# A change to a kernel

A Trainium2 kernel in Tile. Each change is traced through the code before it is run; then its result is given, and at the end why.

## The inputs

From the reference program:

~~~python
kernel_name = 'mk_macaron_d1_jaxref_r4_a65c74'
~~~

The reference program's inputs, by name, type and shape:

~~~text
L0_attn_x: float32 [8, 1024, 256]
L0_attn_gamma_h: float32 [256]
L0_attn_wq_h: float32 [256, 512]
L0_attn_wkv_h: float32 [256, 1024]
L0_attn_wo_h: float32 [512, 256]
L0_attn_ln_g: float32 [256]
L0_attn_ln_b: float32 [256]
L0_attn_wqkv_l: float32 [256, 1536]
L0_attn_wo_l: float32 [512, 256]
L0_attn_rt_q: float32 [256]
L0_attn_rt_kv: float32 [256]
L0_ffn_router_w: float32 [256, 8]
L0_ffn_router_b: float32 [8]
L0_ffn_W1: float32 [8, 256, 128]
L0_ffn_b1: float32 [8, 128]
L0_ffn_W2: float32 [8, 128, 256]
L0_ffn_b2: float32 [8, 256]
~~~

## The kernel

This version passes the check below. Parts that the changes do not touch are left out, as marked.

~~~python
from contextlib import ExitStack
import concourse.bass as bass
import concourse.tile as tile
from concourse import mybir
from concourse.bass import ts
from concourse.masks import make_identity
from concourse._compat import with_exitstack
F32 = mybir.dt.float32
F32R = mybir.dt.float32r
BF16 = mybir.dt.bfloat16
I32 = mybir.dt.int32
AF = mybir.ActivationFunctionType
ALU = mybir.AluOpType
AX = mybir.AxisListType
PSUM = bass.MemoryType.PSUM
DRAM = bass.MemoryType.DRAM
SP = mybir.EngineType.SP
SYNC = mybir.DependencyInfo(mybir.DependencyClass.Sync, mybir.DependencyReason.DATA)
P = 128
B, N, D = 8, 1024, 256
NT = N // P
KD = D // P
E, FE = 8, 128
H, DH, W = 8, 64, 64
INNER = H * DH
NP_ = H // 2
NSEL = 256
HALF = 512
NB = 2 * NT + E - 1
EPS = 1e-5
NEG = -3.0e38
@with_exitstack
def macaron(
    ctx: ExitStack,
    tc: tile.TileContext,
# ... lines 36 to 51 left out
):
    nc = tc.nc
    ve, ac, po, pe = nc.vector, nc.scalar, nc.gpsimd, nc.tensor
    cons = ctx.enter_context(tc.tile_pool(name="cons", bufs=1))
    dram = ctx.enter_context(tc.tile_pool(name="dram", bufs=1, space=DRAM))
    def const(shape, name, dt=F32):
        return cons.tile(shape, dt, tag=name, name=name)
    def load(pool, src, name):
        t = pool.tile(list(src.shape), F32, tag=name, name=name)
        nc.scalar.dma_start(out=t, in_=src)
        return t
# ... lines 63 to 65 left out
    ident = const([P, P], "ident")
# ... lines 67 to 69 left out
    before = const([P, P], "before", BF16)
# ... lines 71 to 75 left out
    after = const([P, P], "after", BF16)
# ... lines 77 to 88 left out
    )
    def iota(shape, name, pattern, base, chan, dt=F32):
        t = const(shape, name, dt)
        po.iota(
            t, pattern=pattern, base=base, channel_multiplier=chan,
            allow_small_or_imprecise_dtypes=True,
        )
        return t
# ... lines 97 to 105 left out
    x1d = [dram.tile([N, D + 1], F32, tag=f"x1d{b}", name=f"x1d{b}") for b in range(B)]
    hrd = [dram.tile([N, D], F32, tag=f"hrd{b}", name=f"hrd{b}") for b in range(B)]
    xg = [dram.tile([NB * P, D], F32, tag=f"xg{i}", name=f"xg{i}") for i in range(2)]
    yg = [dram.tile([NB * P, D], F32, tag=f"yg{i}", name=f"yg{i}") for i in range(2)]
    b2hl = const([2 * E, D], "b2hl", F32R)
    mv2 = const([P, B, NT, 2], "mv2")
    rs2 = const([P, B, NT], "rs2")
    def split(dst_hi, dst_lo, src):
        ve.tensor_copy(dst_hi, src)
        ve.tensor_tensor(dst_lo, src, dst_hi, op=ALU.subtract)
    with tc.tile_pool(name="init", bufs=1) as ip:
        zero = ip.tile([P, 4, D], F32, tag="zero", name="zero")
        po.memset(zero, 0.0)
        for g in xg:
            for b in range(0, NB, 4):
                n = min(4, NB - b)
                nc.sync.dma_start(
                    out=g[b * P : (b + n) * P, :].rearrange("(t p) d -> p t d", p=P),
                    in_=zero[:, :n, :],
                )
        b2_sb = ip.tile([2 * E, D], F32, tag="b2_sb", name="b2_sb")
        for i in range(2):
            nc.scalar.dma_start(out=b2_sb[i * E : (i + 1) * E, :], in_=b2)
        b2h = ip.tile([2 * E, D], F32R, tag="b2h", name="b2h")
        b2l = ip.tile([2 * E, D], F32R, tag="b2l", name="b2l")
        split(b2h, b2l, b2_sb)
        nc.sync.dma_start(out=b2hl.bitcast(F32)[:E, :], in_=b2h.bitcast(F32)[:E, :])
        nc.sync.dma_start(out=b2hl.bitcast(F32)[E:, :], in_=b2l.bitcast(F32)[E:, :])
    def stats(pool, src, mv, rstd, n):
        st = pool.tile([P, NT, 6], F32, tag="st", name=f"st_{n}", bufs=2)
        vs = pool.tile([P, NT], F32, tag="vs", name=f"vs_{n}", bufs=2)
        for t in range(NT):
            ve.bn_stats(st[:, t, :], src[:, t, :])
            ve.bn_aggr(mv[:, t, :], st[:, t, :])
        ve.tensor_scalar_add(vs, mv[:, :, 1], EPS)
        po.tensor_tensor(rstd, vs, mhalf, op=ALU.pow)
    def normalise(dst, src, mv, rstd, t):
        ve.tensor_scalar(
            dst, src, mv[:, t, 0:1], rstd[:, t : t + 1], op0=ALU.subtract, op1=ALU.mult
        )
    def small(pool, shape, name, n, dt=F32, bufs=1):
        return pool.tile(shape, dt, tag=name, name=f"{name}_{n}", bufs=bufs)
    def ffn(sp, pp, h, par, n):
        def bank(name):
            return pp.tile([P, HALF], F32, tag="f", name=f"{name}_{n}")
        mv = small(sp, [P, NT, 2], "mv", n, bufs=2)
        rstd = small(sp, [P, NT], "rstd", n, bufs=2)
        stats(sp, h, mv, rstd, n)
        y = small(sp, [P, NT, D], "y", n)
        for t in range(NT):
            normalise(y[:, t, :], h[:, t, :], mv, rstd, t)
        lg = small(sp, [P, NT, E], "lg", n)
        for hf in range(2):
            yT = small(sp, [P, KD, HALF], "yT", f"{n}_{hf}")
            for k in range(KD):
                pt = bank(f"pt{hf}{k}")
                for i in range(4):
                    pe.transpose(pt[:, ts(i, P)], y[:, 4 * hf + i, ts(k, P)], ident)
                ac.copy(yT[:, k, :], pt)
            pl = bank(f"pl{hf}")
            for i in range(4):
                for k in range(KD):
# ... lines 168 to 176 left out
            )
        def over_e(a):
            return a.unsqueeze(2).to_broadcast([P, NT, E])
        oh = small(sp, [P, 2, NT, E], "oh", n)
# ... lines 181 to 190 left out
            ve.tensor_tensor(key, cur, over_e(top[:, k, :]), op=ALU.is_equal)
            ve.tensor_tensor(
                key, key, first.unsqueeze(1).to_broadcast([P, NT, E]), op=ALU.mult
            )
            ve.tensor_reduce(kmx, key, axis=AX.X, op=ALU.max)
            ve.tensor_tensor(oh[:, k], key, over_e(kmx), op=ALU.is_equal)
        gt = small(sp, [P, 2, NT], "gt", n)
        rr = small(sp, [P, NT], "rr", n)
        ve.tensor_tensor(rr, top[:, 1, :], top[:, 0, :], op=ALU.subtract)
        ac.activation(rr, rr, AF.Exp)
        den = small(sp, [P, NT], "den", n)
        ve.tensor_scalar(den, rr, 1.0, 2.0, op0=ALU.add, op1=ALU.mult)
        ve.reciprocal(gt[:, 0, :], den)
        ve.tensor_tensor(gt[:, 1, :], gt[:, 0, :], rr, op=ALU.mult)
        mask = small(sp, [P, NT, E], "mask", n, BF16)
        ve.tensor_tensor(mask, oh[:, 0], oh[:, 1], op=ALU.add)
        pc = bank("pc")[:, : (NT + 1) * E].rearrange("p (t e) -> p t e", e=E)
        pe.matmul(pc[:, :NT, :], before, mask, start=True, stop=False, skip_group_check=True)
        for t in range(NT):
            pe.matmul(
                pc[:, t + 1 :, :], ones,
                mask[:, t : t + 1, :].to_broadcast([P, NT - t, E]),
# ... lines 213 to 229 left out
            op0=ALU.mult, op1=ALU.add,
        )
        for k in range(2):
            ve.tensor_tensor(oh[:, k], oh[:, k], pos, op=ALU.mult)
        sl = small(sp, [P, 2, NT], "sl", n)
        ve.tensor_reduce(sl, oh, axis=AX.X, op=ALU.add)
        slot = small(sp, [P, 2, NT], "slot", n, I32, bufs=2)
        ve.tensor_copy(slot, sl)
        ve.tensor_tensor(nb, nb, off, op=ALU.add)
        ebc = small(sp, [1, NB, E], "ebc", n)
        ve.tensor_tensor(
            ebc, blk[0:1].unsqueeze(2).to_broadcast([1, NB, E]),
            nb[0:1].unsqueeze(1).to_broadcast([1, NB, E]), op=ALU.is_ge,
        )
        ebf = small(sp, [1, NB], "ebf", n)
        ve.tensor_reduce(ebf, ebc, axis=AX.X, op=ALU.add)
        eb = small(sp, [1, NB], "eb", n, I32, bufs=2)
        ve.tensor_scalar_min(eb, ebf, float(E - 1))
        ends = small(sp, [P, 2, 2, E], "ends", n)
        for i in range(2):
# ... lines 250 to 260 left out
        hotb = small(sp, [2 * E, NB], "hotb", n, F32R, bufs=2)
        ve.scalar_tensor_tensor(
            hotb, blk[: 2 * E], col[:, 0:1], hotf, op0=ALU.is_ge, op1=ALU.mult
        )
        scat = []
        for t in range(NT):
            for k in range(2):
                i = po.indirect_dma_start(
                    out=xg[par][:, :],
                    out_offset=bass.IndirectOffsetOnAxis(ap=slot[:, k, t : t + 1], axis=0),
                    in_=y[:, t, :],
                    in_offset=None,
                ).ins
                if scat:
                    tc.declare_no_dep(i, group=f"scat_{n}", reason="slots are distinct")
                tc.add_to_no_dep_group(f"scat_{n}", i)
                scat.append(i)
        def weights(src, q0, nq, width):
            t = small(sp, [P, 4, KD * FE + 1], "rec", f"{n}_{q0}_{width}", bufs=3)
            for i in range(nq):
                e = nc.values_load(
                    eb[0:1, q0 + i : q0 + i + 1], engines=(SP,), min_val=0, max_val=E - 1,
                    skip_runtime_bounds_check_because="at most E - 1",
                )
                nc.sync.dma_start(
                    out=t[:, i, :width],
                    in_=src[bass.ds(e, 1)].rearrange("a p c -> p (a c)"),
                )
            return t
        def slots(d, q0, nq):
            return d[q0 * P : (q0 + nq) * P, :].rearrange("(t p) d -> p t d", p=P)
        act = small(sp, [P, NB, P], "act", n)
        for q0 in range(0, NB, 4):
            nq = min(4, NB - q0)
            xr = small(sp, [P, 4, D], "xr", f"{n}_{q0}", bufs=2)
            ld = nc.sync.dma_start(out=xr[:, :nq, :], in_=slots(xg[par], q0, nq)).ins
            for i in scat:
                tc.add_manual_dep(ld, i.name, SYNC, reason="rows in their slots")
            r1 = weights(wrec1, q0, nq, KD * FE + 1)
            ph = bank(f"ph{q0}").rearrange("p (i f) -> p i f", i=4)
            for i0 in range(0, nq, 2):
                ni = min(2, nq - i0)
                pt = bank(f"px{q0}{i0}").rearrange("p (i k s) -> p i k s", i=2, k=KD)
                xT = small(sp, [P, 2, KD, P], "xT", f"{n}_{q0}_{i0}", bufs=2)
                for i in range(ni):
                    for k in range(KD):
                        pe.transpose(pt[:, i, k, :], xr[:, i0 + i, ts(k, P)], ident)
                ac.copy(xT[:, :ni], pt[:, :ni])
                for i in range(ni):
                    for k in range(KD):
                        pe.matmul(
                            ph[:, i0 + i, :], r1[:, i0 + i, ts(k, FE)], xT[:, i, k, :],
                            start=(k == 0), stop=(k == KD - 1),
                        )
# ... lines 315 to 319 left out
        for q0 in range(0, NB, 4):
            nq = min(4, NB - q0)
            r2 = weights(wrec2, q0, nq, D)
            for i0 in range(0, nq, 2):
                ni = min(2, nq - i0)
                py = bank(f"py{q0}{i0}").rearrange("p (i d) -> p i d", i=2)
                for i in range(ni):
                    b = q0 + i0 + i
                    pe.matmul(
                        py[:, i, :], act[:, b, :], r2[:, i0 + i, :D], start=True, stop=False
                    )
                    pe.matmul(
                        py[:, i, :], hotb[:, b : b + 1].to_broadcast([2 * E, P]), b2hl,
                        start=False, stop=True,
                    )
                yr = small(sp, [P, 2, D], "yr", f"{n}_{q0}_{i0}", bufs=2)
                ac.copy(yr[:, :ni, :], py[:, :ni, :])
                nc.sync.dma_start(out=slots(yg[par], q0 + i0, ni), in_=yr[:, :ni, :])
        for t in range(NT):
            for k in range(2):
                r = small(sp, [P, D], "row", f"{n}_{t}_{k}", bufs=4)
                po.indirect_dma_start(
                    out=r,
                    out_offset=None,
                    in_=yg[par][:, :],
                    in_offset=bass.IndirectOffsetOnAxis(ap=slot[:, k, t : t + 1], axis=0),
                )
                ve.scalar_tensor_tensor(
                    h[:, t, :], r, gt[:, k, t : t + 1], h[:, t, :],
                    op0=ALU.mult, op1=ALU.add,
                )
    def softmax(sp, sim, width, a, n):
        m = sim.shape[1]
        nmax = small(sp, [P, 2], "nmax", n, bufs=3)[:, :m]
        ve.tensor_reduce(nmax, sim, axis=AX.X, op=ALU.max, negate=True)
        asum = small(sp, [P, 2], "asum", n, bufs=3)[:, :m]
        for i in range(m):
            ac.activation(
                a[:, i, :width], sim[:, i, :], AF.Exp, bias=nmax[:, i : i + 1],
                accum_out=asum[:, i : i + 1],
            )
        ve.reciprocal(asum, asum)
        po.tensor_tensor(
            a[:, :, :width], a[:, :, :width],
            asum.unsqueeze(2).to_broadcast([P, m, width]), op=ALU.mult,
        )
    def halves(dst_hi, dst_lo, src):
        ac.copy(dst_hi, src)
        ve.tensor_tensor(dst_lo, src, dst_hi, op=ALU.subtract)
    def fold(sp, dst, pav, width, n):
        tmp = small(sp, [DH, HALF], "tmp", n, bufs=2)
        ac.copy(tmp[:, :width], pav[DH:P, :width])
        ve.tensor_tensor(dst, pav[0:DH, :width], tmp[:, :width], op=ALU.add)
    def heavy(sp, pp, wts, sc, b):
        n = f"h{b}"
        wq_sb, wkv_sb, woh_sb, gam16 = wts
        def bank(name):
            return pp.tile([P, HALF], F32, tag="g", name=f"{name}_{n}")
        ps = bank("ps")
        pe.transpose(ps[: 2 * NT, :P], sc.rearrange("p r t -> p (r t)"), ident)
        scT = small(sp, [2 * NT, P], "scT", n)
        ac.copy(scT, ps[: 2 * NT, :P])
        sd = dram.tile([2 * NT, P], F32, tag="sd", name=f"sd_{n}", bufs=2)
        nc.sync.dma_start(out=sd, in_=scT)
        rows = small(sp, [P, 2, N], "rows", n)
        nc.sync.dma_start(
            out=rows.rearrange("p r i -> p (r i)"),
            in_=sd.rearrange("a b -> (a b)").partition_broadcast(P),
        )
        prk = bank("prk")[:, : 2 * NT].rearrange("p (r t) -> p r t", r=2)
        ve.memset(prk, 0.0)
        for r in range(2):
# ... lines 392 to 419 left out
        for r in range(2):
            for t in range(NT):
                hot = small(sp, [P, NSEL], "hot", f"{n}_{r}_{t}", BF16, bufs=3)
                ve.tensor_scalar(hot, iota_s, rank[:, r, t : t + 1], None, op0=ALU.is_equal)
                for jc in range(2):
                    pe.matmul(
                        pid[:, r, jc, :], hot[:, ts(jc, P)], tok[:, t, :],
                        start=False, stop=False, skip_group_check=True,
                    )
        idf = small(sp, [P, 2, 2], "idf", n)
        ve.tensor_reduce(idf, pid, axis=AX.X, op=ALU.add)
        idx = small(sp, [P, 2, 2], "idx", n, I32, bufs=2)
        ve.tensor_copy(idx, idf)
        zT = small(sp, [P, 2, KD, NSEL], "zT", n)
        for r in range(2):
            pz = bank(f"pz{r}").rearrange("p (k j) -> p k j", k=KD)
            for jc in range(2):
                xs = small(sp, [P, D + 1], "xs", f"{n}_{r}_{jc}", bufs=4)
                po.indirect_dma_start(
                    out=xs,
                    out_offset=None,
                    in_=x1d[b][:, :],
                    in_offset=bass.IndirectOffsetOnAxis(ap=idx[:, r, jc : jc + 1], axis=0),
                )
                xn = small(sp, [P, D], "xn", f"{n}_{r}_{jc}", bufs=2)
                ve.tensor_scalar_mul(xn, xs[:, :D], xs[:, D : D + 1])
                for k in range(KD):
                    pe.transpose(pz[:, k, ts(jc, P)], xn[:, ts(k, P)], ident)
            for k in range(KD):
                ve.tensor_scalar_mul(zT[:, r, k, :], pz[:, k, :], gam16[:, k : k + 1])
# ... lines 450 to 465 left out
        for jc in range(2):
            pv = bank(f"pv{jc}")
            for k in range(KD):
                pe.matmul(
                    pv, zT[:, 1, k, ts(jc, P)], wkv_sb[:, k, INNER:],
                    start=(k == 0), stop=(k == KD - 1),
                )
            halves(
                hv[:, jc, :, :DH], hv[:, jc, :, DH:], pv.rearrange("p (h d) -> p h d", h=H)
            )
        hoT = small(sp, [P, NP_, NSEL], "hoT", n)
        for p in range(NP_):
            for j in range(2):
                m = f"{n}_{p}_{j}"
                r = slice(j * DH, (j + 1) * DH)
                sim = pp.tile([P, 2, NSEL], F32, tag="sim", name=f"sim_{m}")
                for qt in range(2):
                    pe.matmul(
                        sim[:, qt, :], hq[r, p, ts(qt, P)], hk[r, p, :], start=True, stop=True
                    )
                a = small(sp, [P, 2, NSEL], "a", m, bufs=2)
                softmax(sp, sim, NSEL, a, m)
                pa = pp.tile([P, 2, NSEL], F32, tag="pa", name=f"pa_{m}")
                for kc in range(2):
                    for qt in range(2):
                        pe.transpose(pa[:, kc, ts(qt, P)], a[:, qt, ts(kc, P)], ident)
                ah = small(sp, [P, 2, NSEL], "ah", m, F32R, bufs=2)
                al = small(sp, [P, 2, NSEL], "al", m, F32R, bufs=2)
                halves(ah, al, pa)
                pav = bank(f"pav{p}{j}")[:, :NSEL]
                i = 0
                for kc in range(2):
                    for half in (ah, al):
                        pe.matmul(
                            pav, hv[:, kc, 2 * p + j, :], half[:, kc, :],
                            start=(i == 0), stop=(i == 3),
                        )
                        i += 1
                fold(sp, hoT[r, p, :], pav, NSEL, m)
        for qt in range(2):
            pho = bank(f"pho{qt}")
            for p in range(NP_):
                pe.matmul(
                    pho[:, :D], hoT[:, p, ts(qt, P)], woh_sb[:, p, :],
                    start=(p == 0), stop=(p == NP_ - 1),
                )
            ho = small(sp, [P, D], "ho", f"{n}_{qt}", bufs=2)
            ac.copy(ho, pho[:, :D])
            po.indirect_dma_start(
                out=hrd[b][:, :],
                out_offset=bass.IndirectOffsetOnAxis(ap=idx[:, 0, qt : qt + 1], axis=0),
                in_=ho,
                in_offset=None,
                compute_op=ALU.add,
            )
    def tiles(d):
        return d.rearrange("(t p) d -> p t d", p=P)
    def pass1(ctx):
        wp = ctx.enter_context(tc.tile_pool(name="w1", bufs=1))
        hp = ctx.enter_context(tc.tile_pool(name="h1", bufs=2))
        sp = ctx.enter_context(tc.tile_pool(name="s1", bufs=1))
        pf = ctx.enter_context(tc.tile_pool(name="pf1", bufs=2, space=PSUM))
        pp = ctx.enter_context(tc.tile_pool(name="pp1", bufs=2, space=PSUM))
        def load_h(b):
            h = hp.tile([P, NT, D], F32, tag="h", name=f"h{b}")
            nc.sync.dma_start(out=h, in_=tiles(x[b]))
            return h
        h_next = load_h(0)
        rt_sb = wp.tile([P, 2, D], F32, tag="rt_sb", name="rt_sb")
        nc.scalar.dma_start(out=rt_sb, in_=rt.partition_broadcast(P))
        gam16 = load(wp, gamma_h, "gam")
        ve.tensor_scalar_mul(gam16, gam16, D**0.5)
        wts = (load(wp, wq_h, "wq"), load(wp, wkv_h, "wkv"), load(wp, wo_h, "woh"), gam16)
        for b in range(B):
            h = h_next
            if b + 1 < B:
                h_next = load_h(b + 1)
            ffn(sp, pf, h, b % 2, f"f{b}")
            nc.sync.dma_start(out=tiles(hrd[b]), in_=h)
            mv = small(sp, [P, NT, 2], "mva", b, bufs=2)
            rstd = small(sp, [P, NT], "rsa", b, bufs=2)
            stats(sp, h, mv, rstd, f"a{b}")
            x1 = small(sp, [P, NT, D + 1], "x1", b)
            sc = small(sp, [P, 2, NT], "sc", b, bufs=2)
            for t in range(NT):
                normalise(x1[:, t, :D], h[:, t, :], mv, rstd, t)
                for r in range(2):
                    junk = small(sp, [P, D], "junk", f"{b}_{t}_{r}", bufs=2)
                    ve.scalar_tensor_tensor(
                        junk, x1[:, t, :D], 1.0, rt_sb[:, r, :],
                        op0=ALU.mult, op1=ALU.mult, accum_out=sc[:, r, t : t + 1],
                    )
            stats(sp, x1[:, :, :D], mv2[:, b], rs2[:, b], f"b{b}")
            n2 = small(sp, [P, NT], "n2", b)
            ve.tensor_tensor(n2, mv2[:, b, :, 0], mv2[:, b, :, 0], op=ALU.mult)
            ve.tensor_tensor(n2, n2, mv2[:, b, :, 1], op=ALU.add)
            ve.tensor_scalar(n2, n2, float(D), 1e-24, op0=ALU.mult, op1=ALU.max)
            po.tensor_tensor(x1[:, :, D], n2, mhalf, op=ALU.pow)
            nc.sync.dma_start(out=tiles(x1d[b]), in_=x1)
            heavy(sp, pp, wts, sc, b)
    def pass2(ctx):
        wp = ctx.enter_context(tc.tile_pool(name="w2", bufs=1))
        hp = ctx.enter_context(tc.tile_pool(name="h2", bufs=2))
        sp = ctx.enter_context(tc.tile_pool(name="s2", bufs=1))
        pf = ctx.enter_context(tc.tile_pool(name="pf2", bufs=2, space=PSUM))
        pp = ctx.enter_context(tc.tile_pool(name="pp2", bufs=2, space=PSUM))
        lng_sb = load(wp, ln_g, "lng_sb")
        lnb_sb = load(wp, ln_b, "lnb_sb")
        wol_sb = load(wp, wo_l, "wol_sb")
        wh = wp.tile([P, KD, 3 * INNER], F32R, tag="wh", name="wh")
        wl = wp.tile([P, KD, 3 * INNER], F32R, tag="wl", name="wl")
        for k in range(KD):
            for i in range(3):
                t = hp.tile([P, NT, D], F32, tag="h", name=f"wld{k}{i}")
                t = t.rearrange("p t d -> p (t d)")[:, :INNER]
                nc.scalar.dma_start(out=t, in_=wqkv_l[:, k, ts(i, INNER)])
                split(wh[:, k, ts(i, INNER)], wl[:, k, ts(i, INNER)], t)
        qd = wp.tile([P, 2 * NT, 2 * W], F32, tag="qd", name="qd")
        po.memset(qd, 0.0)
        NA = 4
        ab = [wp.tile([P, 512], F32, tag=f"ab{i}", name=f"ab{i}") for i in range(NA)]
        for a in ab:
            po.memset(a[:, 192:256], 0.0)
        NR = 4
        rh = wp.tile([P, NR, 4, 2 * W], F32R, tag="rh", name="rh")
        rl = wp.tile([P, NR, 4, 2 * W], F32R, tag="rl", name="rl")
        rhf = rh.rearrange("p c s q -> p (c s) q")
        rlf = rl.rearrange("p c s q -> p (c s) q")
        def bank(name):
            return pf.tile([P, HALF], F32, tag="f", name=name)
        for b in range(B):
            n = f"l{b}"
            xh = small(sp, [P, KD, N], "xh", n, F32R)
            xl = small(sp, [P, KD, N], "xl", n, F32R)
            for hf in range(2):
                pt = [bank(f"pt_{n}_{hf}_{k}") for k in range(KD)]
                for i in range(4):
                    t = 4 * hf + i
                    xt = small(sp, [P, D], "xt", f"{n}_{t}", bufs=3)
                    nc.sync.dma_start(out=xt, in_=x1d[b][ts(t, P), :D])
                    normalise(xt, xt, mv2[:, b], rs2[:, b], t)
                    for k in range(KD):
                        pe.transpose(pt[k][:, ts(i, P)], xt[:, ts(k, P)], ident)
                for k in range(KD):
                    xf = small(sp, [P, HALF], "xf", f"{n}_{hf}_{k}", bufs=2)
                    ac.activation(
                        xf, pt[k], AF.Identity, bias=lnb_sb[:, k : k + 1],
                        scale=lng_sb[:, k : k + 1],
                    )
                    split(xh[:, k, ts(hf, HALF)], xl[:, k, ts(hf, HALF)], xf)
            def project(pt, w0, wn, t0, tn, tokens_out):
                i = 0
                for k in range(KD):
                    for wx, xx in ((wh, xh), (wl, xh), (wh, xl)):
                        w_ = wx[:, k, w0 : w0 + wn]
                        x_ = xx[:, k, t0 : t0 + tn]
                        l, r = (x_, w_) if tokens_out else (w_, x_)
                        pe.matmul(pt, l, r, start=(i == 0), stop=(i == 3 * KD - 1))
                        i += 1
            loT = small(sp, [P, NP_, N], "loT", n)
            for p in range(NP_):
# ... lines 627 to 640 left out
                for hf in range(2):
# ... lines 642 to 646 left out
                    for j in range(2):
# ... lines 648 to 652 left out
                        )
                def scores(out, w, k0, kn):
                    pe.matmul(out, qd[:, w, :], kT[:, k0 : k0 + kn], start=True, stop=True)
                pav = {}
                def times_v(c):
                    for j in range(2):
                        for w0, wn in (
                            ((0, 3),) if c == 0 else
                            ((5, 3), (8, 1)) if c == 3 else
                            ((7, 1), (8, 3)) if c == 4 else
                            ((13, 3),) if c == 7 else ((2 * c - 1, 4),)
                        ):
                            hf = w0 // NT
                            opens = (c, w0) in ((0, 0), (3, 8))
                            closes = (c, w0) in ((4, 7), (7, 13))
                            if opens:
                                pav[j, hf] = pp.tile(
                                    [P, HALF], F32, tag="pav", name=f"pav_{n}_{p}_{j}_{hf}"
                                )
                            dst = pav[j, hf][:, (w0 - NT * hf) * W : (w0 - NT * hf + wn) * W]
                            s0 = w0 - (2 * c - 1)
                            for i, half in enumerate((rh, rl)):
                                pe.matmul(
                                    dst,
                                    v[:, c, 2 * (p % 2) + j, :],
                                    half[:, c % NR, s0 : s0 + wn, j * W : (j + 1) * W],
                                    start=(opens and i == 0),
                                    stop=(closes and i == 1),
                                    skip_group_check=True,
                                )
                            if closes:
                                fold(
                                    sp, loT[j * DH : (j + 1) * DH, p, ts(hf, HALF)],
                                    pav[j, hf], HALF, f"{n}_{p}_{j}_{hf}",
                                )
                def edge(w, c, slot):
                    m = f"{n}_{p}_e{w}"
                    sim = pp.tile([P, 1, P], F32, tag="sim", name=f"sim_{m}")
                    scores(sim[:, 0, :], w, c * P, P)
                    a = small(sp, [P, 1, P], "ae", m, bufs=2)
                    softmax(sp, sim, P, a, m)
                    pa = pp.tile([P, P], F32, tag="pa", name=f"pa_{m}")
                    pe.transpose(pa, a[:, 0, :], ident)
                    halves(rh[:, c % NR, slot, :], rl[:, c % NR, slot, :], pa)
                edge(0, 0, 1)
                for c in range(1, NT):
                    m = f"{n}_{p}_{c}"
                    sim = pp.tile([P, 2, 3 * W], F32, tag="sim", name=f"sim_{m}")
                    for i in range(2):
                        w = 2 * c - 1 + i
                        scores(sim[:, i, :], w, (w - 1) * W, 3 * W)
                    a = ab[(p * (NT - 1) + c - 1) % NA]
                    softmax(sp, sim, 3 * W, a.rearrange("p (i k) -> p i k", i=2), m)
                    pa = pp.tile([P, 4, P], F32, tag="pa", name=f"pa_{m}")
                    for i, k0 in enumerate((0, 3 * W, 2 * W, 5 * W)):
                        pe.transpose(pa[:, i, :], a[:, k0 : k0 + P], ident)
                    q = 4 * ((c - 1) % NR) + 2
                    if c % NR:
                        halves(rhf[:, q : q + 4, :], rlf[:, q : q + 4, :], pa)
                    else:
                        halves(rhf[:, q : q + 2, :], rlf[:, q : q + 2, :], pa[:, 0:2, :])
                        halves(rhf[:, 0:2, :], rlf[:, 0:2, :], pa[:, 2:4, :])
                    times_v(c - 1)
                edge(2 * NT - 1, NT - 1, 2)
                times_v(NT - 1)
            h = hp.tile([P, NT, D], F32, tag="h", name=f"g{b}")
            for t in range(NT):
                hr = small(sp, [P, D], "hr", f"{n}_{t}", bufs=3)
                nc.sync.dma_start(out=hr, in_=hrd[b][ts(t, P), :])
                pw = bank(f"pw_{n}_{t}")
                for p in range(NP_):
                    pe.matmul(
                        pw[:, :D], loT[:, p, ts(t, P)], wol_sb[:, p, :],
                        start=(p == 0), stop=(p == NP_ - 1),
                    )
                ve.tensor_tensor(h[:, t, :], pw[:, :D], hr, op=ALU.add)
            ffn(sp, pf, h, b % 2, f"g{b}")
            nc.sync.dma_start(out=tiles(out[b]), in_=h)
    for one_pass in (pass1, pass2):
        with ExitStack() as c:
            one_pass(c)
def kernel(**inputs):
    import numpy as np
    import concourse.bacc as bacc
    from concourse.bass_utils import run_bass_kernel_spmd
    def rows(a):
        a = np.asarray(a)
        return a.reshape(-1, P, a.shape[-1]).transpose(1, 0, 2)
    def column(a):
        return np.asarray(a).reshape(-1, P).T
    at = {k[len("L0_attn_") :]: v for k, v in inputs.items() if k.startswith("L0_attn_")}
    ff = {k[len("L0_ffn_") :]: v for k, v in inputs.items() if k.startswith("L0_ffn_")}
    w1 = np.asarray(ff["W1"]).reshape(E, KD, P, FE).transpose(0, 2, 1, 3)
# ... lines 746 to 766 left out
    for name, a in given.items():
        a = np.ascontiguousarray(a)
        arrays[f"in_{name}"] = a
        args.append(
            nc.dram_tensor(f"in_{name}", a.shape, mybir.dt.from_np(a.dtype), kind="ExternalInput").ap()
        )
    args.append(nc.dram_tensor("out_x", (B, N, D), F32, kind="ExternalOutput").ap())
    with tile.TileContext(nc) as tc:
        macaron(tc, *args)
    r = run_bass_kernel_spmd(nc, [arrays], core_ids=[0])
    return r.results[0]["out_x"]
~~~

## The check

Each version is built for the chip and then run in the instruction-level simulator with its race detector on. The run must end, and the outputs must be finite and agree with the reference within bounds. A version can fail by a data race, a semaphore race, a deadlock, NaN or inf, wrong values, a read of memory that it has not written, or a refusal by the build. The simulator fills memory that was never written with NaN and refuses most reads of bytes that still belong to an earlier tile. Tile gives a tile its slot at its first write; tiles of one tag take their slots in the order in which the code first writes them, while other ready work may be reordered; a deadlock over slots is found when the kernel is built.

## Change 1, to the kernel above

~~~diff
--- before.py
+++ after.py
@@ -131,9 +131,13 @@
         split(b2h, b2l, b2_sb)
         nc.sync.dma_start(out=b2hl.bitcast(F32)[:E, :], in_=b2h.bitcast(F32)[:E, :])
         nc.sync.dma_start(out=b2hl.bitcast(F32)[E:, :], in_=b2l.bitcast(F32)[E:, :])
-    def stats(pool, src, mv, rstd, n):
-        st = pool.tile([P, NT, 6], F32, tag="st", name=f"st_{n}", bufs=2)
-        vs = pool.tile([P, NT], F32, tag="vs", name=f"vs_{n}", bufs=2)
+    def small(pool, shape, name, n, dt=F32, bufs=1):
+        return pool.tile(shape, dt, tag=name, name=f"{name}_{n}", bufs=bufs)
+    def tiles(d):
+        return d.rearrange("(t p) d -> p t d", p=P)
+    def stats(pool, src, mv, rstd, kind, n):
+        st = small(pool, [P, NT, 6], f"st{kind}", n)
+        vs = small(pool, [P, NT], f"vs{kind}", n)
         for t in range(NT):
             ve.bn_stats(st[:, t, :], src[:, t, :])
             ve.bn_aggr(mv[:, t, :], st[:, t, :])
@@ -143,14 +147,12 @@
         ve.tensor_scalar(
             dst, src, mv[:, t, 0:1], rstd[:, t : t + 1], op0=ALU.subtract, op1=ALU.mult
         )
-    def small(pool, shape, name, n, dt=F32, bufs=1):
-        return pool.tile(shape, dt, tag=name, name=f"{name}_{n}", bufs=bufs)
-    def ffn(sp, pp, h, par, n):
+    def dispatch(sp, pp, h, par, n):
         def bank(name):
-            return pp.tile([P, HALF], F32, tag="f", name=f"{name}_{n}")
+            return pp.tile([P, HALF], F32, tag="r", name=f"{name}_{n}")
         mv = small(sp, [P, NT, 2], "mv", n, bufs=2)
         rstd = small(sp, [P, NT], "rstd", n, bufs=2)
-        stats(sp, h, mv, rstd, n)
+        stats(sp, h, mv, rstd, "f", n)
         y = small(sp, [P, NT, D], "y", n)
         for t in range(NT):
             normalise(y[:, t, :], h[:, t, :], mv, rstd, t)
@@ -194,7 +196,7 @@
             )
             ve.tensor_reduce(kmx, key, axis=AX.X, op=ALU.max)
             ve.tensor_tensor(oh[:, k], key, over_e(kmx), op=ALU.is_equal)
-        gt = small(sp, [P, 2, NT], "gt", n)
+        gt = small(sp, [P, 2, NT], "gt", n, bufs=3)
         rr = small(sp, [P, NT], "rr", n)
         ve.tensor_tensor(rr, top[:, 1, :], top[:, 0, :], op=ALU.subtract)
         ac.activation(rr, rr, AF.Exp)
@@ -233,7 +235,7 @@
             ve.tensor_tensor(oh[:, k], oh[:, k], pos, op=ALU.mult)
         sl = small(sp, [P, 2, NT], "sl", n)
         ve.tensor_reduce(sl, oh, axis=AX.X, op=ALU.add)
-        slot = small(sp, [P, 2, NT], "slot", n, I32, bufs=2)
+        slot = small(sp, [P, 2, NT], "slot", n, I32, bufs=3)
         ve.tensor_copy(slot, sl)
         ve.tensor_tensor(nb, nb, off, op=ALU.add)
         ebc = small(sp, [1, NB, E], "ebc", n)
@@ -275,6 +277,11 @@
                     tc.declare_no_dep(i, group=f"scat_{n}", reason="slots are distinct")
                 tc.add_to_no_dep_group(f"scat_{n}", i)
                 scat.append(i)
+        return dict(h=h, par=par, n=n, scat=scat, eb=eb, hotb=hotb, slot=slot, gt=gt)
+    def experts(sp, pp, f):
+        par, n, scat, eb, hotb = (f[k] for k in ("par", "n", "scat", "eb", "hotb"))
+        def bank(name):
+            return pp.tile([P, HALF], F32, tag="f", name=f"{name}_{n}")
         def weights(src, q0, nq, width):
             t = small(sp, [P, 4, KD * FE + 1], "rec", f"{n}_{q0}_{width}", bufs=3)
             for i in range(nq):
@@ -335,6 +342,8 @@
                 yr = small(sp, [P, 2, D], "yr", f"{n}_{q0}_{i0}", bufs=2)
                 ac.copy(yr[:, :ni, :], py[:, :ni, :])
                 nc.sync.dma_start(out=slots(yg[par], q0 + i0, ni), in_=yr[:, :ni, :])
+    def combine(sp, f):
+        h, par, n, slot, gt = (f[k] for k in ("h", "par", "n", "slot", "gt"))
         for t in range(NT):
             for k in range(2):
                 r = small(sp, [P, D], "row", f"{n}_{t}_{k}", bufs=4)
@@ -370,11 +379,10 @@
         tmp = small(sp, [DH, HALF], "tmp", n, bufs=2)
         ac.copy(tmp[:, :width], pav[DH:P, :width])
         ve.tensor_tensor(dst, pav[0:DH, :width], tmp[:, :width], op=ALU.add)
-    def heavy(sp, pp, wts, sc, b):
-        n = f"h{b}"
-        wq_sb, wkv_sb, woh_sb, gam16 = wts
+    def choose(sp, pp, sc, b):
+        n = f"c{b}"
         def bank(name):
-            return pp.tile([P, HALF], F32, tag="g", name=f"{name}_{n}")
+            return pp.tile([P, HALF], F32, tag="r", name=f"{name}_{n}")
         ps = bank("ps")
         pe.transpose(ps[: 2 * NT, :P], sc.rearrange("p r t -> p (r t)"), ident)
         scT = small(sp, [2 * NT, P], "scT", n)
@@ -430,6 +438,12 @@
         ve.tensor_reduce(idf, pid, axis=AX.X, op=ALU.add)
         idx = small(sp, [P, 2, 2], "idx", n, I32, bufs=2)
         ve.tensor_copy(idx, idf)
+        return idx
+    def heavy(sp, p1, p2, wts, idx, b):
+        n = f"h{b}"
+        wq_sb, wkv_sb, woh_sb, gam16 = wts
+        def bank(name):
+            return p2.tile([P, HALF], F32, tag="g", name=f"{name}_{n}")
         zT = small(sp, [P, 2, KD, NSEL], "zT", n)
         for r in range(2):
             pz = bank(f"pz{r}").rearrange("p (k j) -> p k j", k=KD)
@@ -478,14 +492,14 @@
             for j in range(2):
                 m = f"{n}_{p}_{j}"
                 r = slice(j * DH, (j + 1) * DH)
-                sim = pp.tile([P, 2, NSEL], F32, tag="sim", name=f"sim_{m}")
+                sim = p2.tile([P, 2, NSEL], F32, tag="sim", name=f"sim_{m}")
                 for qt in range(2):
                     pe.matmul(
                         sim[:, qt, :], hq[r, p, ts(qt, P)], hk[r, p, :], start=True, stop=True
                     )
                 a = small(sp, [P, 2, NSEL], "a", m, bufs=2)
                 softmax(sp, sim, NSEL, a, m)
-                pa = pp.tile([P, 2, NSEL], F32, tag="pa", name=f"pa_{m}")
+                pa = p1.tile([P, 2, NSEL], F32, tag="pa", name=f"pa_{m}")
                 for kc in range(2):
                     for qt in range(2):
                         pe.transpose(pa[:, kc, ts(qt, P)], a[:, qt, ts(kc, P)], ident)
@@ -518,33 +532,25 @@
                 in_offset=None,
                 compute_op=ALU.add,
             )
-    def tiles(d):
-        return d.rearrange("(t p) d -> p t d", p=P)
+    def pool(ctx, name, bufs=1, space=None):
+        kw = {} if space is None else {"space": space}
+        return ctx.enter_context(tc.tile_pool(name=name, bufs=bufs, **kw))
     def pass1(ctx):
-        wp = ctx.enter_context(tc.tile_pool(name="w1", bufs=1))
-        hp = ctx.enter_context(tc.tile_pool(name="h1", bufs=2))
-        sp = ctx.enter_context(tc.tile_pool(name="s1", bufs=1))
-        pf = ctx.enter_context(tc.tile_pool(name="pf1", bufs=2, space=PSUM))
-        pp = ctx.enter_context(tc.tile_pool(name="pp1", bufs=2, space=PSUM))
-        def load_h(b):
-            h = hp.tile([P, NT, D], F32, tag="h", name=f"h{b}")
-            nc.sync.dma_start(out=h, in_=tiles(x[b]))
-            return h
-        h_next = load_h(0)
+        wp = pool(ctx, "w1")
+        hp = pool(ctx, "h1", 4)
+        sp = pool(ctx, "s1")
+        p1 = pool(ctx, "pa1", 1, PSUM)
+        p2 = pool(ctx, "pb1", 2, PSUM)
         rt_sb = wp.tile([P, 2, D], F32, tag="rt_sb", name="rt_sb")
         nc.scalar.dma_start(out=rt_sb, in_=rt.partition_broadcast(P))
         gam16 = load(wp, gamma_h, "gam")
         ve.tensor_scalar_mul(gam16, gam16, D**0.5)
         wts = (load(wp, wq_h, "wq"), load(wp, wkv_h, "wkv"), load(wp, wo_h, "woh"), gam16)
-        for b in range(B):
-            h = h_next
-            if b + 1 < B:
-                h_next = load_h(b + 1)
-            ffn(sp, pf, h, b % 2, f"f{b}")
+        def norms(h, b):
             nc.sync.dma_start(out=tiles(hrd[b]), in_=h)
-            mv = small(sp, [P, NT, 2], "mva", b, bufs=2)
-            rstd = small(sp, [P, NT], "rsa", b, bufs=2)
-            stats(sp, h, mv, rstd, f"a{b}")
+            mv = small(sp, [P, NT, 2], "mva", b)
+            rstd = small(sp, [P, NT], "rsa", b)
+            stats(sp, h, mv, rstd, "a", b)
             x1 = small(sp, [P, NT, D + 1], "x1", b)
             sc = small(sp, [P, 2, NT], "sc", b, bufs=2)
             for t in range(NT):
@@ -555,20 +561,35 @@
                         junk, x1[:, t, :D], 1.0, rt_sb[:, r, :],
                         op0=ALU.mult, op1=ALU.mult, accum_out=sc[:, r, t : t + 1],
                     )
-            stats(sp, x1[:, :, :D], mv2[:, b], rs2[:, b], f"b{b}")
+            stats(sp, x1[:, :, :D], mv2[:, b], rs2[:, b], "b", b)
             n2 = small(sp, [P, NT], "n2", b)
             ve.tensor_tensor(n2, mv2[:, b, :, 0], mv2[:, b, :, 0], op=ALU.mult)
             ve.tensor_tensor(n2, n2, mv2[:, b, :, 1], op=ALU.add)
             ve.tensor_scalar(n2, n2, float(D), 1e-24, op0=ALU.mult, op1=ALU.max)
             po.tensor_tensor(x1[:, :, D], n2, mhalf, op=ALU.pow)
             nc.sync.dma_start(out=tiles(x1d[b]), in_=x1)
-            heavy(sp, pp, wts, sc, b)
+            return sc
+        f, sc, idx = {}, {}, {}
+        for i in range(B + 4):
+            if 0 <= i - 4 < B:
+                heavy(sp, p1, p2, wts, idx[i - 4], i - 4)
+            if 0 <= i - 3 < B:
+                idx[i - 3] = choose(sp, p1, sc[i - 3], i - 3)
+            if 0 <= i - 2 < B:
+                combine(sp, f[i - 2])
+                sc[i - 2] = norms(f[i - 2]["h"], i - 2)
+            if 0 <= i - 1 < B:
+                experts(sp, p2, f[i - 1])
+            if i < B:
+                h = hp.tile([P, NT, D], F32, tag="h", name=f"h{i}")
+                nc.sync.dma_start(out=h, in_=tiles(x[i]))
+                f[i] = dispatch(sp, p1, h, i % 2, f"f{i}")
     def pass2(ctx):
-        wp = ctx.enter_context(tc.tile_pool(name="w2", bufs=1))
-        hp = ctx.enter_context(tc.tile_pool(name="h2", bufs=2))
-        sp = ctx.enter_context(tc.tile_pool(name="s2", bufs=1))
-        pf = ctx.enter_context(tc.tile_pool(name="pf2", bufs=2, space=PSUM))
-        pp = ctx.enter_context(tc.tile_pool(name="pp2", bufs=2, space=PSUM))
+        wp = pool(ctx, "w2")
+        hp = pool(ctx, "h2", 2)
+        sp = pool(ctx, "s2")
+        p1 = pool(ctx, "pa2", 1, PSUM)
+        p2 = pool(ctx, "pb2", 2, PSUM)
         lng_sb = load(wp, ln_g, "lng_sb")
         lnb_sb = load(wp, ln_b, "lnb_sb")
         wol_sb = load(wp, wo_l, "wol_sb")
@@ -592,24 +613,26 @@
         rhf = rh.rearrange("p c s q -> p (c s) q")
         rlf = rl.rearrange("p c s q -> p (c s) q")
         def bank(name):
-            return pf.tile([P, HALF], F32, tag="f", name=name)
-        for b in range(B):
+            return p1.tile([P, HALF], F32, tag="q", name=name)
+        def light(b):
             n = f"l{b}"
             xh = small(sp, [P, KD, N], "xh", n, F32R)
             xl = small(sp, [P, KD, N], "xl", n, F32R)
             for hf in range(2):
-                pt = [bank(f"pt_{n}_{hf}_{k}") for k in range(KD)]
+                xts = []
                 for i in range(4):
                     t = 4 * hf + i
-                    xt = small(sp, [P, D], "xt", f"{n}_{t}", bufs=3)
+                    xt = small(sp, [P, D], "xt", f"{n}_{t}", bufs=5)
                     nc.sync.dma_start(out=xt, in_=x1d[b][ts(t, P), :D])
                     normalise(xt, xt, mv2[:, b], rs2[:, b], t)
-                    for k in range(KD):
-                        pe.transpose(pt[k][:, ts(i, P)], xt[:, ts(k, P)], ident)
+                    xts.append(xt)
                 for k in range(KD):
-                    xf = small(sp, [P, HALF], "xf", f"{n}_{hf}_{k}", bufs=2)
+                    pt = bank(f"pt_{n}_{hf}_{k}")
+                    for i in range(4):
+                        pe.transpose(pt[:, ts(i, P)], xts[i][:, ts(k, P)], ident)
+                    xf = small(sp, [P, HALF], "xf", f"{n}_{hf}_{k}", bufs=1)
                     ac.activation(
-                        xf, pt[k], AF.Identity, bias=lnb_sb[:, k : k + 1],
+                        xf, pt, AF.Identity, bias=lnb_sb[:, k : k + 1],
                         scale=lng_sb[:, k : k + 1],
                     )
                     split(xh[:, k, ts(hf, HALF)], xl[:, k, ts(hf, HALF)], xf)
@@ -666,7 +689,7 @@
                             opens = (c, w0) in ((0, 0), (3, 8))
                             closes = (c, w0) in ((4, 7), (7, 13))
                             if opens:
-                                pav[j, hf] = pp.tile(
+                                pav[j, hf] = p2.tile(
                                     [P, HALF], F32, tag="pav", name=f"pav_{n}_{p}_{j}_{hf}"
                                 )
                             dst = pav[j, hf][:, (w0 - NT * hf) * W : (w0 - NT * hf + wn) * W]
@@ -687,23 +710,23 @@
                                 )
                 def edge(w, c, slot):
                     m = f"{n}_{p}_e{w}"
-                    sim = pp.tile([P, 1, P], F32, tag="sim", name=f"sim_{m}")
+                    sim = p2.tile([P, 1, P], F32, tag="sim", name=f"sim_{m}")
                     scores(sim[:, 0, :], w, c * P, P)
                     a = small(sp, [P, 1, P], "ae", m, bufs=2)
                     softmax(sp, sim, P, a, m)
-                    pa = pp.tile([P, P], F32, tag="pa", name=f"pa_{m}")
+                    pa = p1.tile([P, P], F32, tag="pa", name=f"pa_{m}")
                     pe.transpose(pa, a[:, 0, :], ident)
                     halves(rh[:, c % NR, slot, :], rl[:, c % NR, slot, :], pa)
                 edge(0, 0, 1)
                 for c in range(1, NT):
                     m = f"{n}_{p}_{c}"
-                    sim = pp.tile([P, 2, 3 * W], F32, tag="sim", name=f"sim_{m}")
+                    sim = p2.tile([P, 2, 3 * W], F32, tag="sim", name=f"sim_{m}")
                     for i in range(2):
                         w = 2 * c - 1 + i
                         scores(sim[:, i, :], w, (w - 1) * W, 3 * W)
                     a = ab[(p * (NT - 1) + c - 1) % NA]
                     softmax(sp, sim, 3 * W, a.rearrange("p (i k) -> p i k", i=2), m)
-                    pa = pp.tile([P, 4, P], F32, tag="pa", name=f"pa_{m}")
+                    pa = p1.tile([P, 4, P], F32, tag="pa", name=f"pa_{m}")
                     for i, k0 in enumerate((0, 3 * W, 2 * W, 5 * W)):
                         pe.transpose(pa[:, i, :], a[:, k0 : k0 + P], ident)
                     q = 4 * ((c - 1) % NR) + 2
@@ -726,8 +749,16 @@
                         start=(p == 0), stop=(p == NP_ - 1),
                     )
                 ve.tensor_tensor(h[:, t, :], pw[:, :D], hr, op=ALU.add)
-            ffn(sp, pf, h, b % 2, f"g{b}")
-            nc.sync.dma_start(out=tiles(out[b]), in_=h)
+            return h
+        f = {}
+        for i in range(B + 1):
+            if i:
+                experts(sp, p1, f[i - 1])
+                combine(sp, f[i - 1])
+                nc.sync.dma_start(out=tiles(out[i - 1]), in_=f[i - 1]["h"])
+            if i < B:
+                h = light(i)
+                f[i] = dispatch(sp, p1, h, i % 2, f"g{i}")
     for one_pass in (pass1, pass2):
         with ExitStack() as c:
             one_pass(c)
@@ -771,7 +802,7 @@
             nc.dram_tensor(f"in_{name}", a.shape, mybir.dt.from_np(a.dtype), kind="ExternalInput").ap()
         )
     args.append(nc.dram_tensor("out_x", (B, N, D), F32, kind="ExternalOutput").ap())
-    with tile.TileContext(nc) as tc:
+    with tile.TileContext(nc, schedule_with_timeline_sim=True) as tc:
         macaron(tc, *args)
     r = run_bass_kernel_spmd(nc, [arrays], core_ids=[0])
     return r.results[0]["out_x"]
~~~

### Trace

1. The hunks in order.
   - `small` and `tiles` move up. `stats` takes a `kind`: tags `stf`, `sta`, `stb` and `vsf`, `vsa`, `vsb`, one buffer each.
   - `ffn` splits. `dispatch` uses PSUM tag `r`, and `gt` and `slot` go to three buffers; it returns a dict. `experts` uses PSUM tag `f`; `combine` gathers into `h`.
   - `heavy` splits. `choose` uses PSUM tag `r` and returns `idx`; `heavy` takes `g` and `sim` from `p2` and `pa` from `p1`.
   - `pass1`: `hp` has 4 buffers, PSUM pools are `pa1` (1) and `pb1` (2), `mva` and `rsa` drop to 1, and a loop of B + 4 trips runs five stages.
   - `pass2`: PSUM pools are `pa2` (1) and `pb2` (2). `light` uses tag `q` in `p1`, `xt` has 5 buffers, `xf` has 1, and each `pt` is filled in turn. `pav` and `sim` come from `p2`, `pa` from `p1`. The loop calls `experts(sp, p1, f[i - 1])`, then `combine`, the store, `light` and `dispatch`.
   - `TileContext` gets `schedule_with_timeline_sim=True`.

2. PSUM count, pass 1. `p1` holds `r` and `pa` at one buffer: 2 banks. `p2` holds `f`, `g`, `sim` at two: 6 banks. The widest tile is 512 fp32, one 2 KiB bank. The sum is 8, and the Trainium skill's PSUM page gives 8 banks per partition. Pass 2: `p1` holds `q`, `pa`, `r`, `f` at one, 4 banks; `p2` holds `pav`, `sim` at two, 4 banks. Again 8. Space closes, but four tags in pass 2 now have a single slot, so each needs a lifetime check.

3. SBUF growth. Pass 1: `h` goes from 2 to 4 slots of 8·256·4 = 8192 bytes, so +16384. Visible tiles of pass 1 come to roughly 180 KiB with constants, under about 208 KiB, though unseen tiles prevent an exact total. Pass 2: `xt` 3 to 5 is +2048, `xf` 2 to 1 is −2048, `st`/`vs` from two to one is −224, `gt` +64·2 and `slot` +64. The net is −32 bytes, ignoring padding. No space failure is indicated.

4. `stats` in pass 1. Is a single `stf` or `vsa` overwritten too early? `vs` is read by the `pow` that writes `rstd`, and that read precedes the next trip's first write in code, so the next tile simply waits for the release. The tags by kind keep different shapes of use apart.

5. Rotation in pass 1, trip i = 4: `heavy` 0, `choose` 1, `combine` and `norms` 2, `experts` 3, `dispatch` 4. Live `h` before dispatch: h2 (finished in this trip by `norms`), h3, and then h4, at most 3 of 4. `slot` and `gt`: f2 is read by `combine`, f3 is waiting, f4 is written, 3 of 3. `eb` and `hotb`: f3 is read by `experts` before f4 is written, 2 of 2. `idx[0]` is read by `heavy` before `idx[1]` is written. `sc[1]` is read by `choose` before `sc[2]` is written. Trip 0 only dispatches; trip 11 only runs `heavy` 7, with `idx[7]` from trip 10. Every name exists before its read.

6. DRAM parity. In trip 4 `combine` reads `yg[0]` for f2, `experts` handles parity 1, and `dispatch` scatters into `xg[0]`. `experts` 2 read `xg[0]` one trip earlier. The accesses are tracked on tiles, and the scatter group only drops edges among scatters of the same `scat_{n}`. The loads keep their manual edges through `scat` in the dict.

7. Tag `r`, one slot, in `dispatch`. `pt00` is written by transposes and drained by `ac.copy(yT[:, k, :], pt)` before `pt01` is written; `pl0` then reads `yT`, not `pt`. The drain of `pl`, the later use of `pc`, and the part of `choose` between `prk` and `pid` are left out, so nothing is claimed there.

8. Tag `q` in `light`. For hf = 0, k = 0: `pt` gets four transposes from `xts[0..3]`, then the activation drains it, then k = 1 follows. Four `xt` are live and there are 5 slots. This rewrite removes the two simultaneous `pt` tiles. `pw` is also drained per t by the add. The bank uses inside the `p` loop are partly left out.

9. `heavy` with a single `pa`: four transposes, then `halves(ah, al, pa)`, and only then the next `pa`. The scheduler can hold the next transposes until the release. In pass 2 `pa` in `edge` and in the `c` loop is likewise drained before the next one.

10. Tag `f` in `experts`. How many tiles of it must be live together? For q0 = 0, NB = 23, nq = min(4, 23) = 4, so i0 takes 0 and 2.
    - i0 = 0: `px00` is first written by `pe.transpose(pt[:, i, k, :], ...)`; `ac.copy(xT[:, :ni], pt[:, :ni])` drains it. `ph0` gets its slot at its first write, the matmul `ph[:, i0 + i, :]`, after that copy. One slot suffices so far.
    - i0 = 2: `px02` is first written by its transposes. `ph0` already has columns 0 and 1 and must still get columns 2 and 3 from `r1[:, i0 + i, ...]` and `xT` of this trip.
    Those matmuls need the copy of `px02`, and `px02` needs a slot of tag `f`.

11. Pass 1 calls `experts(sp, p2, ...)`: two slots, one for `ph0` and one for each `px` in turn. That works for q0 = 0 to 16 and for q0 = 20 with nq = 3.

12. Pass 2 calls `experts(sp, p1, f[i - 1])`, with `p1 = pool(ctx, "pa2", 1, PSUM)`, and the tile call gives no `bufs` of its own. One slot exists. `ph0` cannot be released until all its accessors finish, including the i0 = 2 matmuls. Those wait for `xT`, which waits for `px02`, which waits for `ph0`'s slot. The cycle is closed. Could reordering help? `px02` written ahead of `ph0` would break the first-write order of the tag, and the code writes `ph0` first. The left-out lines after the i0 loop only follow it, so they cannot free `ph0` earlier. Tag `r` is separate and gives no spare slot.

13. The later stage, `py{q0}{i0}`, is drained by the `yr` copy before the next and would live with one slot. Only the `ph`/`px` overlap fails, and it is met at i = 1 of the pass 2 loop.

14. Weighing. The pass 1 rotation is sound in the printed lines. The wait cycle in pass 2 holds on every schedule, and slot deadlocks are found at build time, before any value is simulated. The forecast is a deadlock over the single `f` slot of `pa2`; the remaining doubt lies in unseen lines and the new scheduler flag.

Verdict before the run: it deadlocks (chance of passing: 3 in 100).

### Result

The version deadlocked.

~~~text
DeadlockException: Deadlock detected!
Tile rec_g0_12_257_13303 (needed by I-13307, InstDMACopy from kernel.py::292) is waiting for a slot of tag 'rec' of pool 's2' (bufs=3); all of that tag's slots are held by rec_g0_0_257_13174, rec_g0_4_257_13217, rec_g0_8_257_13260.
Tile xr_g0_8_13258 (needed by I-13259, InstDMACopy from kernel.py::303) is waiting for a slot of tag 'xr' of pool 's2' (bufs=2); all of that tag's slots are held by xr_g0_0_13172, xr_g0_4_13215.
Tile px02_g0_13203 (needed by I-13205, InstMatmult from kernel.py::314) is waiting for a slot of tag 'f' of pool 'pa2' (bufs=1); all of that tag's slots are held by ph0_g0_13191.
Tile hr_l2_3_16785 (needed by I-16786, InstDMACopy from kernel.py::744) is waiting for a slot of tag 'hr' of pool 's2' (bufs=3); all of that tag's slots are held by hr_l2_0_16761, hr_l2_1_16769, hr_l2_2_16777.
Tile xt_l3_5_17585 (needed by I-17586, InstDMACopy from kernel.py::626) is waiting for a slot of tag 'xt' of pool 's2' (bufs=5); all of that tag's slots are held by xt_l3_0_17552, xt_l3_1_17555, xt_l3_2_17558, xt_l3_3_17561, xt_l3_4_17582.
Tile pw_l2_1_16771 (needed by I-16772, InstMatmult from kernel.py::747) is waiting for a slot of tag 'q' of pool 'pa2' (bufs=1); all of that tag's slots are held by pw_l2_0_16763.
Tile g2_16760 (needed by I-16768, InstTensorTensor from kernel.py::751) is waiting for a slot of tag 'h' of pool 'h2' (bufs=2); all of that tag's slots are held by g0_12906, g1_14833.
If the tiles on a line above must be live at the same time, raise bufs= for their tag or give some of them another tag.
  line 805, in kernel: with tile.TileContext(nc, schedule_with_timeline_sim=True) as tc:
~~~

## Trying a fix

Steps 10 to 12 found this: `ph0_g0` holds the only `f` slot of `pa2` (bufs=1) while `px02_g0` waits for it; the `rec` and `xr` lines queue behind. With eight banks taken, draining both `px` before `ph` first writes supplies room without another bank.

~~~diff
--- before.py
+++ after.py
@@ -305,5 +305,5 @@
                 tc.add_manual_dep(ld, i.name, SYNC, reason="rows in their slots")
             r1 = weights(wrec1, q0, nq, KD * FE + 1)
-            ph = bank(f"ph{q0}").rearrange("p (i f) -> p i f", i=4)
+            xTs = []
             for i0 in range(0, nq, 2):
                 ni = min(2, nq - i0)
@@ -314,5 +314,8 @@
                         pe.transpose(pt[:, i, k, :], xr[:, i0 + i, ts(k, P)], ident)
                 ac.copy(xT[:, :ni], pt[:, :ni])
-                for i in range(ni):
+                xTs.append(xT)
+            ph = bank(f"ph{q0}").rearrange("p (i f) -> p i f", i=4)
+            for i0, xT in zip(range(0, nq, 2), xTs):
+                for i in range(min(2, nq - i0)):
                     for k in range(KD):
                         pe.matmul(
~~~

The order on tag `f` becomes `px00`, `px02`, `ph0`, each drained before the next, so one slot suffices. Two `xT` now live together, exactly its two buffers; no bank or SBUF byte is added. The message names no waiting tile of pass 1 and none of tag `r`, which favours those single slots. The drain of `ph` is left out, and a race or a fault in values that the deadlock hid could still show. Chance of passing: 85 in 100.

The patched version passed the check.

The run confirms that one `f` slot suffices once both `px` copies precede `ph`'s first write, though the drain of `ph` is a left-out line; the patched version was not run on a chip. The patch cures the cycle. It gives up an overlap in pass 2: the first pair's products wait for the second pair's copy, and the first `xT` stays held until those products are done. In pass 1 tag `f` has two slots, so `ph0` can take the slot that `px00` leaves: its first write must follow the first write of `px02`, but need not wait for that tile's copy.

## Why change 1 failed

Tile frees a slot only when every access to the tile that holds it is done, and tiles of one tag take slots in the code's order of first writes. An accumulator that is still being filled therefore cannot give its slot to the staging tile it depends on. Before the change, `pf2` had `bufs=2`, so tag `f` had a slot for each of the two.

On a chip. The build stops while the instructions are being ordered, so no program exists and nothing reaches a chip.

The trace in hindsight. The forecast was right, and steps 10 and 12 decided it. Steps 7 and 8 left bank uses open. The `q` wait was likely a consequence, since the `add` that drains a `pw` tile needs the next `h` slot. The patched version keeps every pool and tag of the change and passes, which bears out step 13: with the `ph`/`px` overlap gone, no other single slot blocks, and the scheduler flag brings no fault that this check finds.

To carry over. When a change moves a helper to a pool with fewer buffers, list for each tag the tiles live together inside the helper's loops; an accumulator that is already written cannot share one slot with a staging tile that its later writes need. They can share it when every such staging tile is drained before the accumulator's first write.
